# A change to a kernel

A Trainium2 kernel in raw Bass. Each change is traced through the code before it is run; then its result is given, and at the end why.

## The inputs

From the reference program:

~~~python
kernel_name = 'mk_lm_tower_d1_tok_ids1024_r4_3a3f6a'
~~~

The reference program's inputs, by name, type and shape:

~~~text
x: int32 [4, 512]
L0_tok_W: float32 [50257, 256]
L0_attn_Wq: float32 [256, 256]
L0_attn_bq: float32 [256]
L0_attn_Wk: float32 [256, 256]
L0_attn_bk: float32 [256]
L0_attn_Wv: float32 [256, 256]
L0_attn_bv: float32 [256]
L0_attn_Wo: float32 [256, 256]
L0_attn_bo: float32 [256]
L0_ffn_W_qkv: float32 [256, 768]
L0_ffn_b_qkv: float32 [768]
L0_ffn_W_gate: float32 [256, 8]
L0_ffn_b_gate: float32 [8]
L0_ffn_W_experts: float32 [8, 256, 256]
L0_ffn_b_experts: float32 [8, 256]
~~~

## The kernel

This version passes the check below. Parts that the changes do not touch are left out, as marked.

~~~python
from contextlib import ExitStack
import numpy as np
import concourse.bass as bass
from concourse import mybir
F32 = mybir.dt.float32
BF16 = mybir.dt.bfloat16
I32 = mybir.dt.int32
U32 = mybir.dt.uint32
ALU = mybir.AluOpType
ACT = mybir.ActivationFunctionType
AX = mybir.AxisListType
P = 128
B = 4
T = 512
NT = T // P
D = 256
NC = D // P
H = 16
HD = D // H
G = 4
GH = H // G
E = 8
TOP_K = 2
PARTS = 3
# ... lines 25 to 28 left out
KROWS = SHIFT_ROW + 2
VW = 32
VSTRIDE = 20
VCOLS = (H - 1) * VSTRIDE + VW
UNITS = G * NT
# ... lines 34 to 37 left out
LOCAL, FULL = 0, 1
# ... lines 39 to 46 left out
STAGES = ((LOCAL, 0), (LOCAL, 1), (LOCAL, 2), (FULL, 0), (LOCAL, 3), (FULL, 1), (FULL, 2), (FULL, 3))
LAST = len(STAGES) - 1
STAGE = {kb: s for s, kb in enumerate(STAGES)}
# ... lines 50 to 62 left out
HALF_SLOTS = 2 * UNITS
X_STEP = (6, 7)
Q_STEPS = {"first": (9, 10, 11, 12), "second": (10, 11, 14, 16), "later": (9, 11, 13, 15)}
V_STEPS = {"first": (13, 14), "second": (19, 21), LOCAL: (10, 12), FULL: (8, 8, 9, 10)}
# ... lines 67 to 72 stand in the diff
SPARSE = 2
PAIR_TILES = SPARSE * NT
EXPERT_TILES = 2 * PAIR_TILES + E
TILE_JOBS = EXPERT_TILES // 2
# ... lines 77 to 84 left out
def at(b, per_batch, k):
    return b * per_batch + k
# ... lines 87 to 91 left out
V_BEFORE = summed_before([len(V_STEPS[kind]) for kind in (LOCAL, FULL)])
# ... lines 93 to 103 left out
    kind = STAGES[s][0]
# ... lines 105 to 109 left out
    after = STAGES[s + 1][0]
    first, end = (-(-TILES[after] * LEAD[after] * (head - H + j) // LEAD[kind]) for j in (0, 1))
    return [(s + 1, k) for k in range(first, end)]
def gate_step_no(b, k):
    return GATE_STEPS * min(b, SPARSE) + DENSE_GATE_STEPS * max(b - SPARSE, 0) + k
# ... lines 115 to 139 left out
    kind = STAGES[s][0]
# ... lines 141 to 145 left out
def q_step(p):
    return Q_STEPS[("first", "second")[p] if p < 2 else "later"]
def v_step(p):
    return V_STEPS[("first", "second")[p] if p < 2 else STAGES[p][0]]
def prep_jobs(what, b, step):
    jobs = []
    if what in ("local", "full"):
# ... lines 153 to 165 left out
    if what == "experts":
        jobs += [(name, b, i) for name, first in (("xs", 0), ("ex", 2)) for i in range(TILE_JOBS)
                 if step == first + 2 * i]
    if what == "dense":
        jobs += [("dx", b, i) for i in range(DENSE_JOBS) if step == 2 * i]
    return jobs
def half_slot_jobs(s, t):
# ... lines 173 to 178 stand in the diff
        if t % 2 == 1 and output_turned(s, t // 2) is not None:
            jobs.append(("o", output_turned(s, t // 2), 0))
    for what, b, first in PREPS[s]:
        jobs += prep_jobs(what, b, t - first)
    return [job for job in jobs if job[0] not in READ_LATER] + [job for job in jobs if job[0] in READ_LATER]
def all_jobs():
    jobs = []
# ... lines 186 to 188 left out
JOBS = all_jobs()
JOB = {job: n for n, job in enumerate(JOBS)}
def tower(nc, x, tok_w, wq, bq, wk, bk, wv, bv, wo, bo, wqkv, bqkv, wg, bg, wexp, bexp, out):
    with ExitStack() as ctx:
        def sb(name, shape, dt=F32):
            return ctx.enter_context(nc.sbuf_tensor(name, shape, dt))
        def sem(name):
            return ctx.enter_context(nc.semaphore(name))
# ... lines 197 to 200 left out
        xT_local = sb("xT_local", [P, NC, T])
        xT_full = [sb(f"xT_full{k}", [P, NC, T]) for k in (0, 1)]
        AOT = xT_local
        w_q = sb("w_q", [P, NC, D])
        w_k = sb("w_k", [P, NC, D])
        w_v = sb("w_v", [P, NC, D])
        w_o = sb("w_o", [P, NC, D])
# ... lines 208 to 220 stand in the diff
        rest = sb("rest", [P, 2, T])
        QS = [sb(f"QS{k}", [P, H, T], BF16) for k in (0, 1)]
        KS = [sb(f"KS{k}", [P, H, T], BF16) for k in (0, 1)]
        VS = [sb(f"VS{k}", [P, NT, VCOLS]) for k in range(3)]
        prob = sb("prob", [P, 2, GH, T])
        prob_local = prob[:, :, :, :].rearrange("p s i (a w) -> p s a i w", a=2)
        OT = sb("OT", [P, T])
        AO = sb("AO", [P, NT, D])
# ... lines 229 to 236 left out
        ident_bf = sb("ident_bf", [P, P], BF16)
# ... lines 238 to 248 left out
        logit = sb("logit", [P, NT, E])
        neg_top = sb("neg_top", [P, NT])
        gexp = sb("gexp", [P, NT, E])
        gden = sb("gden", [P, NT])
# ... lines 253 to 262 stand in the diff
        comb = [sb(f"comb{k}", [P, NT, E]) for k in (0, 1)]
        sel = sb("sel", [P, PAIR_TILES, E], BF16)
        pick = sb("pick", [P, PAIR_TILES, TOP_K, E])
        picked = sb("picked", [P, PAIR_TILES, TOP_K, E])
        weight = sb("weight", [P, PAIR_TILES, TOP_K])
# ... lines 268 to 276 left out
        earlier = sb("earlier", [P, E, E])
# ... lines 278 to 286 left out
        SC = [ctx.enter_context(nc.psum_tensor(f"SC{i}", [P, T], F32)) for i in (0, 1)]
        ST = [ctx.enter_context(nc.psum_tensor(f"ST{i}", [P, T], F32)) for i in range(3)]
        OB = ctx.enter_context(nc.psum_tensor("OB", [P, T], F32))
# ... lines 290 to 295 left out
        s_w = sem("qkv_weights_loaded")
        s_w2 = sem("other_weights_loaded")
        s_const = sem("constants_set")
        s_zero = sem("zeros_set")
        s_ones = sem("ones_set")
# ... lines 301 to 306 left out
        s_xn = sem("xn")
# ... lines 308 to 314 left out
        s_v_ps = sem("v_in_psum")
        s_v = sem("v")
# ... lines 317 to 329 left out
        s_pv = sem("unit_times_v")
        s_OT = sem("OT")
# ... lines 332 to 337 stand in the diff
        s_wo_ps = sem("projected")
        s_h2 = sem("h2")
        s_gs = sem("gate_steps")
        s_gexp = sem("gate_exp")
        s_comb = sem("comb")
        s_comb_parts = sem("comb_parts")
        s_bias_parts = sem("expert_bias_parts")
        s_bias_stack = sem("expert_bias_stacked")
        s_comb_ps = sem("comb_turned")
        s_combT = sem("combT")
# ... lines 348 to 358 left out
        s_xsT = sem("xsT")
# ... lines 360 to 365 left out
        s_dense = sem("dense_output_added")
# ... lines 367 to 373 stand in the diff
        block = ctx.enter_context(nc.Block())
        def bank_of(job):
            return R[JOB[job] % 2]
        def xT_of(p):
            kind, b = STAGES[p]
            return xT_local if kind == LOCAL else xT_full[b % 2]
# ... lines 380 to 389 left out
        def stack(queue, p, m, third, of_k, written, groups=(0, 2)):
# ... lines 391 to 395 left out
            heads = slice(8 * m + GH * groups[0], 8 * m + GH * groups[1])
            part = scratch[p][2 * m + of_k][:, :, n, :].rearrange("r a n t -> r a (n t)")
            first, second = (product[of_k] for product in PRODUCTS[third])
            src = part[:, first:second + 1:second - first] if first < second else \
                part[:, first:first + 1].to_broadcast([HD, 2, part.shape[-1]])
            queue.dma_start((QS, KS)[of_k][p % 2][third:SHIFT_ROW:THIRDS, heads, :].rearrange("r n t -> r (n t)"), src)\
                .then_inc(s_stacked[p % 2][m] if p > 0 else s_first[2 * m + groups[0]], 16)
        @block.sync
        def _(sp):
            sp.dma_start(ids[:, :], x).then_inc(s_ids, 16)
            for dst, src in ((w_q, wq), (w_k, wk), (w_v, wv)):
                sp.dma_start(dst[:, :, :], src.rearrange("(c p) n -> p c n", p=P)).then_inc(s_w, 16)
# ... lines 408 to 427 stand in the diff
                        sp.wait_ge(s_part, at(p, 4, i + 1))
# ... lines 429 to 463 left out
                            load_weights(b, e)
# ... lines 465 to 471 stand in the diff
                if i == 0:
# ... lines 473 to 476 left out
                sp.dma_start(xs[i % X_RING][:, :, :],
# ... lines 478 to 532 left out
        def _(pool):
# ... lines 534 to 547 left out
            pool.wait_ge(s_zero, 6)
# ... lines 549 to 556 left out
            def expert_constants():
                pool.iota(tile_int[:, :], [[1, EXPERT_TILES]], base=0, channel_multiplier=0).then_inc(s_iota, 1)
# ... lines 559 to 564 stand in the diff
                pool.wait_ge(s_no, 3)
                pool.tensor_scalar(tile_slot[:, :], tile_no[:, :], float(P), None, ALU.mult).then_inc(s_no, 1)
                pool.affine_select(out=tri[:, :], in_=ones_bf[:, :], compare_op=ALU.is_gt, fill=0.0, base=0,
                                   pattern=[[1, P]], channel_multiplier=-1).then_inc(s_no, 1)
            def sort_rows(n):
# ... lines 570 to 573 left out
                pool.indirect_dma_start(
                    x_sorted, bass.IndirectOffsetOnAxis(ap=slots[:, b * NT + t, k:k + 1].bitcast(U32), axis=0),
                    xn_of(STAGE[FULL, b])[:, t, :], None).then_inc(s_sorted[b], 16)
# ... lines 577 to 600 left out
            def inv_std(p):
                pool.wait_ge(s_mv, at(p, 2, 2))
                pool.tensor_tensor(var_eps[:, :], var[:, :], eps[:, :], ALU.add).then_inc(s_eps, 1)
                pool.wait_ge(s_eps, p + 1)
                pool.tensor_tensor(rstd[:, :], var_eps[:, :], minus_half[:, :], ALU.pow).then_inc(s_rstd, 1)
                if p >= 2:
                    pool.wait_ge(s_rstd, p + 1)
                    pool.tensor_tensor(offset[:, :], neg_mean[:, :], rstd[:, :], ALU.mult).then_inc(s_offset, 1)
            def third_part(p, i):
# ... lines 610 to 620 stand in the diff
                pool.affine_select(out=own, in_=own, compare_op=ALU.is_ge, fill=0.0, base=0,
                                   pattern=[[0, GH], [1, P]], channel_multiplier=-1).then_inc(s_masked, 1)
            def split_biases():
                pool.wait_ge(s_w2, 16 * OTHER_LOADS)
                pool.tensor_copy(bias_parts[:, 0, :], exp_bias).then_inc(s_bias_parts, 1)
# ... lines 626 to 629 left out
                pool.tensor_copy(bias_parts[:, 1, :], bias_rest).then_inc(s_bias_parts, 1)
# ... lines 631 to 650 left out
            def add_attention(b, g):
                pool.wait_ge(s_norm, G * STAGE[FULL, b] + g + 1)
# ... lines 653 to 657 left out
                pool.tensor_tensor(rows, rows, AF[:, :, columns], ALU.add).then_inc(s_yadd, 1)
            def prep(what, b, step):
                if what in ("local", "full"):
                    p = STAGE[(LOCAL, FULL)[what == "full"], b]
                    if step == (3 if p == 1 else 1):
                        inv_std(p)
# ... lines 664 to 671 stand in the diff
                    for n in range(PAIR_TILES * TOP_K):
                        if step == SCATTER_STEP + n:
# ... lines 674 to 682 left out
            for t in range(START_SLOTS):
# ... lines 684 to 691 left out
                if t == 16:
                    pool.wait_ge(s_w, 16 * QK_LOADS)
            for s in range(len(STAGES)):
                kind, b = STAGES[s]
                for u in range(UNITS):
                    if kind == LOCAL:
# ... lines 698 to 703 stand in the diff
                        if s >= STAGE[LOCAL, B - 1]:
                            pool.wait_ge(s_st_ps, begun(s, t))
# ... lines 706 to 708 left out
                    if group is not None and group < G * LAST and STAGES[group // G][0] == FULL:
# ... lines 710 to 713 left out
        def _(act):
# ... lines 715 to 724 left out
            def norm_apply(p, t):
# ... lines 726 to 729 left out
                act.activation(xn_of(p)[:, t, :], h[:, b * NT + t, :], ACT.Identity, bias=offset[:, t:t + 1],
                               scale=rstd[:, t:t + 1]).then_inc(s_xn, 1)
            def copy_x(p, c):
                kind, b = STAGES[p]
                act.wait_ge(s_x_ps, at(p, NC, c + 1))
                if kind == FULL and b > 1:
                    act.wait_ge(s_qk_ps, at(STAGE[FULL, b - 2], 4, 4))
                    act.wait_ge(s_v_ps, V_BEFORE[STAGE[FULL, b - 2] + 1])
                if kind == LOCAL and b == 3:
                    act.wait_ge(s_wo_ps, at(1, 2, 2))
# ... lines 740 to 745 stand in the diff
                    act.wait_ge(s_qk_ps, at(STAGE[LOCAL, b // 2 + 2], 4, 4))
                else:
                    act.wait_ge(s_wo_ps, at(b, 2, 0))
                act.copy(AOT[:, c, :], bank_of(("ao", b, c))[:, :]).then_inc(s_ao, 1)
            def copy_sorted(i):
# ... lines 751 to 753 left out
                act.copy(xsT[i % 2][:, :], bank_of(("xs", 0, i))[:, :]).then_inc(s_xsT, 1)
            def copy_shift(group):
# ... lines 756 to 758 left out
                turned = bank_of(("shift", group, 0))[:, :].bitcast(BF16)
                act.copy(shiftT[:, :], turned[0:2 * GH * NT, 0:P]).then_inc(s_shT, 1)
# ... lines 761 to 765 left out
            def exps(s, u, e):
# ... lines 767 to 775 left out
                src = ST[n % 3]
                if kind == FULL:
                    act.activation(prob[:, u % 2, e, :], src[:, :], ACT.Exp, scale=SCALE).then_inc(s_prob, 1)
# ... lines 779 to 783 left out
            def prep(what, b, step):
                if what in ("local", "full"):
                    p = STAGE[(LOCAL, FULL)[what == "full"], b]
                    if step in (3, 4) and p >= 2:
                        norm_apply(p, 2 * (step - 3))
                        norm_apply(p, 2 * (step - 3) + 1)
                    for c in range(NC):
                        if step == X_STEP[c]:
                            copy_x(p, c)
                    if what == "full" and step == GATE_STEP + 1:
                        act.wait_ge(s_gs, gate_step_no(b, 6))
                        act.activation(gexp[:, :, :], logit[:, :, :], ACT.Exp).then_inc(s_gexp, 1)
                    for i in range(4):
                        if step == q_step(p)[i] + (1 if p == 0 else 2):
                            second_part(p, i)
                    for i in range(4):
                        if step == q_step(p)[i]:
                            first_part(p, i)
                    if what == "full" and step == COMB_STEP:
                        act.wait_ge(s_comb_ps, b + 1)
# ... lines 804 to 810 stand in the diff
                            copy_AO(b, c)
# ... lines 812 to 815 left out
            act.wait_ge(s_zero, 2)
            act.activation(first_exp[:, :], eps[:, :], ACT.Exp)
            act.wait_ge(s_w, 16 * QK_LOADS)
# ... lines 819 to 852 left out
        def _(dve):
# ... lines 854 to 860 left out
            def mean_var(p):
# ... lines 862 to 873 left out
                dve.scalar_tensor_tensor(out=var[:, :], in0=var[:, :], scalar=1.0 / D, in1=apart[:, :],
                                         op0=ALU.mult, op1=ALU.add).then_inc(s_mv, 1)
            def norm_apply(p, t):
# ... lines 877 to 881 left out
                dve.tensor_scalar(xn_of(p)[:, t, :], h[:, b * NT + t, :], neg_mean[:, t:t + 1], rstd[:, t:t + 1],
                                  ALU.add, ALU.mult).then_inc(s_xn, 1)
            def leave_rest(p, i):
# ... lines 885 to 888 left out
                dve.scalar_tensor_tensor(out=rest[:, i % 2, :], in0=bank_of(("q", p, i))[:, :],
# ... lines 890 to 908 stand in the diff
                head, i = k // n, k % n
                r = ROWS_BEFORE[s] + k
                own_max, bank = neg_max[s % 2], SC[r % 2]
                dve.wait_ge(s_sc_ps, r + 1)
                if kind == FULL:
                    dve.tensor_reduce(own_max[:, i, head:head + 1], bank[:, :], AX.X, ALU.max,
                                      negate=True).then_inc(s_max, 1)
                elif i == 0:
                    for w in (0, 1):
                        first, last = window_columns(w)
                        dve.tensor_reduce(own_max[:, w, head:head + 1], bank[:, first:last], AX.X, ALU.max,
                                          negate=True).then_inc(s_max, 1)
# ... lines 921 to 941 left out
            def normalise(group):
# ... lines 943 to 948 left out
                dve.reciprocal(rden[:, :, :], o[:, :, :, HD]).then_inc(s_rden, 1)
                dve.wait_ge(s_rden, group + 1)
                attention_before(s, g)
                dst = (AO, AF)[kind][:, :, g * GH * HD:(g + 1) * GH * HD]
# ... lines 953 to 955 left out
            def add_projected(b, j):
                dve.wait_ge(s_hb, at(b, NT, NT))
                dve.wait_ge(s_wo_ps, at(b, 2, j + 1))
                rows = h[:, b * NT + 2 * j:b * NT + 2 * j + 2, :]
                dve.tensor_tensor(rows, bank_of(("wo", b, j))[:, :].rearrange("p (t n) -> p t n", t=2), rows,
                                  ALU.add).then_inc(s_h2, 1)
            def gate_step(b, ins, k):
                ins.then_inc(s_gs, 1)
                dve.wait_ge(s_gs, gate_step_no(b, k))
            def gate_logits(b):
                dve.wait_ge(s_gs, gate_step_no(b, NT))
                gate_step(b, dve.tensor_reduce(neg_top[:, :], logit[:, :, :], AX.X, ALU.max, negate=True), 5)
                gate_step(b, dve.tensor_tensor(logit[:, :, :], logit[:, :, :],
                                               neg_top[:, :].unsqueeze(2).to_broadcast([P, NT, E]), ALU.add), 6)
            def gate_weights(b, quarter):
                by_e = gexp[:, :, :].unsqueeze(3).to_broadcast([P, NT, E, E])
                by_j = gexp[:, :, :].unsqueeze(2).to_broadcast([P, NT, E, E])
                if quarter == 0:
                    dve.wait_ge(s_gexp, b + 1)
                    gate_step(b, dve.tensor_reduce(gden[:, :], gexp[:, :, :], AX.X, ALU.add), 7)
                    dve.reciprocal(grec[:, :], gden[:, :])
                    dve.tensor_tensor(above[:, :, :, :], by_j, by_e, ALU.is_gt)
                if quarter == 1:
                    gate_step(b, dve.tensor_tensor(equal[:, :, :, :], by_j, by_e, ALU.is_equal), 8)
                    gate_step(b, dve.tensor_tensor(equal[:, :, :, :], equal[:, :, :, :],
                                                   before[:, :, :].unsqueeze(1).to_broadcast([P, NT, E, E]),
                                                   ALU.mult), 9)
                if quarter == 2:
                    gate_step(b, dve.tensor_tensor(above[:, :, :, :], above[:, :, :, :], equal[:, :, :, :],
                                                   ALU.add), 10)
                    gate_step(b, dve.tensor_reduce(rank[:, :, :], above[:, :, :, :], AX.X, ALU.add), 11)
                if quarter == 3:
                    gate_step(b, dve.scalar_tensor_tensor(out=chosen[:, :, :], in0=rank[:, :, :],
                                                          scalar=TOP_K - 0.5, in1=gexp[:, :, :], op0=ALU.is_lt,
                                                          op1=ALU.mult), 12)
                    dve.tensor_tensor(comb[b % 2][:, :, :], chosen[:, :, :],
                                      grec[:, :].unsqueeze(2).to_broadcast([P, NT, E]), ALU.mult).then_inc(s_comb, 1)
                if quarter == 4 and b < SPARSE:
                    tiles = slice(b * NT, (b + 1) * NT)
                    dve.wait_ge(s_comb, b + 1)
                    dve.tensor_scalar(sel[:, tiles, :], rank[:, :, :], TOP_K - 0.5, None, ALU.is_lt).then_inc(s_sel, 1)
                    for k in range(TOP_K):
                        gate_step(b, dve.tensor_scalar(pick[:, tiles, k, :], rank[:, :, :], float(k), None,
                                                       ALU.is_equal), 13 + k)
                    gate_step(b, dve.tensor_tensor(picked[:, tiles, :, :], pick[:, tiles, :, :],
                                                   comb[b % 2][:, :, :].unsqueeze(2).to_broadcast([P, NT, TOP_K, E]),
                                                   ALU.mult), 15)
                    gate_step(b, dve.tensor_reduce(weight[:, tiles, :], picked[:, tiles, :, :], AX.X, ALU.add), 16)
            def route_step(ins, k):
                ins.then_inc(s_route, 1)
                dve.wait_ge(s_route, k)
            def expert_blocks():
                dve.wait_ge(s_route_ps, 1)
                dve.wait_ge(s_no, 5)
                cols = bank_of(("route", 0, 0))[:, 0:(PAIR_TILES + 1) * E].rearrange("p (t e) -> p t e", e=E)
                route_step(dve.tensor_tensor(
                    over[:, :, :], cols[:, PAIR_TILES, :].unsqueeze(2).to_broadcast([P, E, BLOCKS]),
# ... lines 1013 to 1061 left out
            def add_outputs(b, t):
# ... lines 1063 to 1067 left out
                for k in range(TOP_K):
                    if k > 0:
                        dve.wait_ge(s_moe, 2 * n + k)
                    dve.scalar_tensor_tensor(out=rows, in0=y[n % len(y)][:, k, :],
                                             scalar=weight[:, n, k:k + 1], in1=rows,
                                             op0=ALU.mult, op1=ALU.add).then_inc(s_moe, 1)
            def prep(what, b, step):
                if what in ("local", "full"):
                    p = STAGE[(LOCAL, FULL)[what == "full"], b]
# ... lines 1077 to 1079 left out
                    if step == 1:
                        mean_var(p)
                    if step in (3, 4) and p < 2:
# ... lines 1083 to 1090 stand in the diff
                        if what == "full" and step == GATE_STEP + 3 + 2 * quarter:
                            gate_weights(b, quarter)
# ... lines 1093 to 1105 left out
            def half_slot(s, t, rows):
                for name, of, i in half_slot_jobs(s, t - 1):
                    if name == "q":
# ... lines 1109 to 1114 stand in the diff
                        keep_outputs(i)
                    if name == "dx":
                        add_expert(of, i)
# ... lines 1118 to 1123 left out
            def set_ones(k):
                dve.memset(KS[k][SHIFT_ROW:KROWS, :, :].bitcast(F32), TWO_ONES).then_inc(s_ones, 1)
            for k in range(2):
                set_ones(k)
            for t in range(START_SLOTS):
                half_slot(START, t, first_rows(t))
                if t == VS_ONES:
                    for v in VS:
# ... lines 1132 to 1137 stand in the diff
                    quarters = [rows[i * len(rows) // 4:(i + 1) * len(rows) // 4] for i in range(4)]
                    for step in quarters[0]:
# ... lines 1140 to 1149 left out
            dve.tensor_tensor(rows, rows, AF[:, :, columns], ALU.add).then_inc(s_yadd, 1)
        @block.tensor
        def _(pe):
            def claim(job):
                n = JOB[job]
                if n >= 2:
                    name, of, i = JOBS[n - 2]
                    if name == "shift":
# ... lines 1158 to 1163 stand in the diff
                        pe.wait_ge(s_rest, at(of, 4, i + 1))
                    if name == "v":
                        pe.wait_ge(s_v, V_BEFORE[of] + i + 1)
                        if STAGES[of][0] == FULL:
                            pe.wait_ge(s_gs, gate_step_no(STAGES[of][1], i + 1))
                    if name == "ao":
                        pe.wait_ge(s_ao, at(of, NC, i + 1))
                    if name == "wo":
                        pe.wait_ge(s_h2, at(of, 2, i + 1))
                    if name == "comb":
                        pe.wait_ge(s_combT, of + 1)
                    if name == "eb":
                        pe.wait_ge(s_yb, at(of, 2, i + 1))
                    if name == "route":
                        pe.wait_ge(s_route, 5)
                    if name == "xs":
                        pe.wait_ge(s_xsT, i + 1)
                    if name == "ex":
                        pe.wait_ge(s_ys, i + 1)
                    if name == "dx":
                        pe.wait_ge(s_dense, at(of - SPARSE, NT * E, 2 * (i + 1)))
                return bank_of(job)
# ... lines 1186 to 1188 left out
            def turn_x(p, c):
                bank = claim(("x", p, c))
                for t in range(NT):
                    pe.wait_ge(s_xn, at(p, NT, t + 1))
                    mm = pe.transpose(bank[:, t * P:(t + 1) * P], xn_of(p)[:, t, c * P:(c + 1) * P], ident[:, :])
                mm.then_inc(s_x_ps, 1)
            def project_qk(p, i, between):
# ... lines 1196 to 1199 left out
                for c in range(NC):
# ... lines 1201 to 1204 left out
                    mm = pe.matmul(bank[:, :], w, xT_of(p)[:, c, :], start=(c == 0), stop=(c == NC - 1))
                mm.then_inc(s_qk_ps, 1)
            def project_v(p, j, between):
                kind = STAGES[p][0]
                bank = claim(("v", p, j))
                if kind == FULL:
                    pe.wait_ge(s_xT, at(p, NC, NC))
                for t in (j,) if kind == FULL else (2 * j, 2 * j + 1):
                    if t == 2 * j + 1:
                        between()
                    for c in range(NC):
                        w = w_v[:, c, :] if kind == LOCAL else w_qkv[:, c, 2 * D:3 * D + E]
                        first = t % 2 * D if kind == LOCAL else 0
                        mm = pe.matmul(bank[:, first:first + w.shape[-1]], xT_of(p)[:, c, t * P:(t + 1) * P], w,
                                       start=(c == 0), stop=(c == NC - 1))
                mm.then_inc(s_v_ps, 1)
# ... lines 1221 to 1239 stand in the diff
                for t in range(NT):
                    mm = pe.transpose(bank[:, t * P:(t + 1) * P], AO[:, t, c * P:(c + 1) * P], ident[:, :])
                mm.then_inc(s_ao_ps, 1)
            def project_out(b, j, between):
                bank = claim(("wo", b, j))
                pe.wait_ge(s_ao, at(b, NC, NC))
                for t in (2 * j, 2 * j + 1):
                    if t == 2 * j + 1:
                        between()
                    for c in range(NC):
                        mm = pe.matmul(bank[:, (t % 2) * D:(t % 2 + 1) * D], AOT[:, c, t * P:(t + 1) * P], w_o[:, c, :],
                                       start=(c == 0), stop=(c == NC - 1))
                mm.then_inc(s_wo_ps, 1)
            def count_rows():
                bank = claim(("route", 0, 0))
# ... lines 1255 to 1259 left out
                for t in range(PAIR_TILES):
                    mm = pe.matmul(cols[:, t + 1:, :], ones_bf[:, :],
# ... lines 1262 to 1286 left out
            def dense_expert(b, i, between):
# ... lines 1288 to 1291 left out
                for t in (first, first + 1):
                    if t == first + 1:
                        between()
                    for c in range(NC):
                        mm = pe.matmul(bank[:, t % 2 * D:(t % 2 + 1) * D], xT_full[b % 2][:, c, t * P:(t + 1) * P],
                                       w_exp[n % W_RING][:, c, :], start=(c == 0), stop=(c == NC - 1))
                mm.then_inc(s_ex_ps, 1)
            def turn_shift(group):
                turned = claim(("shift", group, 0))[:, :].bitcast(BF16)
# ... lines 1301 to 1303 left out
            def turn_O(group):
                bank = claim(("o", group, 0))
                pe.wait_ge(s_OT, group + 1)
                for t in range(NT):
                    mm = pe.transpose(bank[:, t * P:(t + 1) * P], OT[:, t * P:(t + 1) * P], ident[:, :])
                mm.then_inc(s_OT_ps, 1)
            def half_slot(s, t, rows):
# ... lines 1311 to 1314 left out
                for n, (name, of, i) in enumerate(half_slot_jobs(s, t)):
                    if n == 2:
                        between()
                    if name == "shift":
# ... lines 1319 to 1324 stand in the diff
                        project_qk(of, i, between)
                    if name == "v":
                        project_v(of, i, between)
                    if name == "ao":
                        turn_AO(of, i)
# ... lines 1330 to 1443 left out
def kernel(**inputs):
# ... lines 1445 to 1448 left out
    for name in _INS:
# ... lines 1450 to 1454 left out
        args.append(nc.dram_tensor(f"in_{name}", a.shape, mybir.dt.from_np(a.dtype), kind="ExternalInput").ap())
# ... lines 1456 to 1459 left out
~~~

## The check

Each version is built for the chip and then run in the instruction-level simulator with its race detector on. The run must end, and the outputs must be finite and agree with the reference within bounds. A version can fail by a data race, a semaphore race, a deadlock, NaN or inf, wrong values, a read of memory that it has not written, or a refusal by the build. The simulator fills memory that was never written with NaN and refuses most reads of bytes that still belong to an earlier tile.

## Change 1, to the kernel above

~~~diff
--- before.py
+++ after.py
@@ -67,6 +67,9 @@
 GATE_STEP, COMB_STEP, EB_STEP = 10, 22, (25, 27)
 SPLIT_STEP = 20
 BIAS_PRODUCTS = ((0, 0), (0, 1), (0, 2), (1, 0), (1, 1), (2, 0))
+BIAS_ROWS = E + 1
+STACK_ROWS = len(BIAS_PRODUCTS) * E + PARTS
+BO_SLOT = 5
 AO_STEP, WO_STEP = (2, 6), (8, 9)
 GATE_STEPS, DENSE_GATE_STEPS = 16, 12
 READ_LATER = ("q", "ex", "dx", "o", "eb", "route")
@@ -173,6 +176,8 @@
     if s > START and t < 0:
         s, t = s - 1, (START_SLOTS if s == 0 else HALF_SLOTS) + t
     jobs = [("shift", 0, 0)] if s == START and t == START_SHIFT else []
+    if (s, t) == (0, 1):
+        jobs.append(("bo", 0, 0))
     if s > START:
         if t % 2 == shift_half(s, t // 2) and shift_turned(s, t // 2) is not None:
             jobs.append(("shift", shift_turned(s, t // 2), 0))
@@ -208,13 +213,14 @@
         w_qkv = sb("w_qkv", [P, NC, 3 * D + E])
         w_exp = [w_q, w_k, w_v] + [sb(f"w_exp{k}", [P, NC, D]) for k in range(W_RING - 3)]
         xs = [sb(f"xs{k}", [P, 2, D]) for k in range(X_RING)]
-        exp_bias, bias_rest = (xs[k][0:E, 0, :] for k in (1, 2))
-        bias_parts = xs[0][0:E, :, :].bitcast(BF16).rearrange("e j n -> e (j n)")[:, 0:PARTS * D]\
+        exp_bias, bias_rest = (xs[k][0:BIAS_ROWS, 0, :] for k in (1, 2))
+        bias_parts = xs[0][0:BIAS_ROWS, :, :].bitcast(BF16).rearrange("e j n -> e (j n)")[:, 0:PARTS * D]\
             .rearrange("e (a n) -> e a n", a=PARTS)
         xsT = [sb(f"xsT{k}", [P, 2 * NC * P]) for k in (0, 1)]
         ys = [sb(f"ys{k}", [P, 2, D]) for k in range(Y_RING)]
         qk_bias = [sb(f"qk_bias{k}", [P, 2, NC]) for k in (0, 1)]
-        v_bias = [sb(f"v_bias{k}", [P, D]) for k in (0, 1)]
+        bv_cols = sb("bv_cols", [P, NC])
+        bv_wide = xsT[1][:, 0:NC * P].rearrange("p (c m) -> p c m", c=NC)
         o_bias = sb("o_bias", [P, D])
         gate_bias = sb("gate_bias", [P, E])
         parts = sb("parts", [P, 4, PARTS, T], BF16)
@@ -253,10 +259,12 @@
         grec = sb("grec", [P, NT])
         above = sb("above", [P, NT, E, E])
         equal = sb("equal", [P, NT, E, E])
-        comb_parts = sb("comb_parts", [P, NT, len(BIAS_PRODUCTS), E], BF16)
+        comb_stack = sb("comb_stack", [P, NT, STACK_ROWS], BF16)
+        comb_ones = comb_stack[:, :, STACK_ROWS - PARTS:STACK_ROWS]
+        comb_parts = comb_stack[:, :, 0:STACK_ROWS - PARTS].rearrange("p t (n e) -> p t n e", e=E)
         comb_rest = sb("comb_rest", [P, NT, E])
-        combT = sb("combT", [len(BIAS_PRODUCTS) * E, T], BF16)
-        bias_stack = sb("bias_stack", [len(BIAS_PRODUCTS) * E, D], BF16)
+        combT = sb("combT", [STACK_ROWS, T], BF16)
+        bias_stack = sb("bias_stack", [STACK_ROWS, D], BF16)
         before = sb("before", [P, E, E])
         rank = sb("rank", [P, NT, E])
         chosen = sb("chosen", [P, NT, E])
@@ -332,6 +340,9 @@
         s_OT_ps = sem("OT_turned")
         s_rden = sem("reciprocals")
         s_norm = sem("group_normalised")
+        s_bv = sem("bv_widened")
+        s_bo_ps = sem("bv_projected")
+        s_bo = sem("bo_complete")
         s_hb = sem("bo_added")
         s_ao_ps = sem("AO_turned")
         s_ao = sem("AOT")
@@ -367,7 +378,7 @@
         s_w_dense = [sem(f"dense_weights{k}") for k in range(W_RING)]
         s_yadd = sem("attention_added")
         s_out = sem("output_written")
-        QK_LOADS, OTHER_LOADS = 9, 10
+        QK_LOADS, OTHER_LOADS = 8, 12
         STACK_PIECES = 2 * THIRDS
         STACK_LOADS = 16 * STACK_PIECES
         STACK_SLOT = 2
@@ -408,20 +419,20 @@
             for j, src in enumerate((bq, bk)):
                 for c in range(NC):
                     sp.dma_start(qk_bias[LOCAL][:, j, c:c + 1], src[c * P:(c + 1) * P].unsqueeze(1)).then_inc(s_w, 16)
-            for dst, src in ((v_bias[LOCAL], bv), (o_bias, bo)):
-                sp.dma_start(dst[:, :], src.rearrange("(a n) -> a n", a=1).to_broadcast([P, D])).then_inc(s_w, 16)
+            sp.dma_start(o_bias[:, :], bo.rearrange("(a n) -> a n", a=1).to_broadcast([P, D])).then_inc(s_w, 16)
             sp.wait_ge(s_rows[0], 16 * NT)
             sp.dma_start(w_o[:, :, :], wo.rearrange("(c p) n -> p c n", p=P)).then_inc(s_w2, 16)
+            for c in range(NC):
+                sp.dma_start(bv_cols[:, c:c + 1], bv[c * P:(c + 1) * P].unsqueeze(1)).then_inc(s_w2, 16)
             sp.dma_start(w_qkv[:, :, 0:3 * D], wqkv.rearrange("(c p) n -> p c n", p=P)).then_inc(s_w2, 16)
             sp.dma_start(w_qkv[:, :, 3 * D:3 * D + E], wg.rearrange("(c p) n -> p c n", p=P)).then_inc(s_w2, 16)
             for j in range(2):
                 for c in range(NC):
                     sp.dma_start(qk_bias[FULL][:, j, c:c + 1], bqkv[j * D + c * P:j * D + (c + 1) * P].unsqueeze(1))\
                         .then_inc(s_w2, 16)
-            sp.dma_start(v_bias[FULL][:, :], bqkv[2 * D:3 * D].rearrange("(a n) -> a n", a=1).to_broadcast([P, D]))\
-                .then_inc(s_w2, 16)
             sp.dma_start(gate_bias[:, :], bg.rearrange("(a n) -> a n", a=1).to_broadcast([P, E])).then_inc(s_w2, 16)
-            sp.dma_start(exp_bias, bexp).then_inc(s_w2, 16)
+            sp.dma_start(exp_bias[0:E, :], bexp).then_inc(s_w2, 16)
+            sp.dma_start(exp_bias[E:BIAS_ROWS, :], bqkv[2 * D:3 * D].rearrange("(a n) -> a n", a=1)).then_inc(s_w2, 16)
             def write_parts(p, m):
                 for i in (2 * m, 2 * m + 1):
                     for a, s_part in enumerate((s_part1, s_part2, s_part3)):
@@ -465,7 +476,10 @@
             def stack_biases():
                 sp.wait_ge(s_bias_parts, 4)
                 for n, (_, a) in enumerate(BIAS_PRODUCTS):
-                    sp.dma_start(bias_stack[n * E:(n + 1) * E, :], bias_parts[:, a, :]).then_inc(s_bias_stack, 16)
+                    sp.dma_start(bias_stack[n * E:(n + 1) * E, :], bias_parts[0:E, a, :]).then_inc(s_bias_stack, 16)
+                for a in range(PARTS):
+                    n = STACK_ROWS - PARTS + a
+                    sp.dma_start(bias_stack[n:n + 1, :], bias_parts[E:BIAS_ROWS, a, :]).then_inc(s_bias_stack, 16)
             def zero_sorted(j):
                 sp.dma_start(x_sorted[j * P:(j + 1) * P, :], ys[0][:, 0, :]).then_inc(s_filled, 16)
             def load_sorted(i):
@@ -559,6 +573,7 @@
                 pool.iota(row_int[:, :], [[0, 1]], base=0, channel_multiplier=1).then_inc(s_iota, 1)
                 pool.memset(ys[0][:, 0, :], 0.0).then_inc(s_iota, 1)
                 pool.memset(ones_bf[:, :], 1.0).then_inc(s_no, 1)
+                pool.memset(comb_ones, 1.0).then_inc(s_zero, 1)
                 pool.wait_ge(s_iota, 3)
                 pool.tensor_copy(tile_no[:, :], tile_int[:, :]).then_inc(s_no, 1)
                 pool.tensor_copy(row_no[:, :], row_int[:, :]).then_inc(s_no, 1)
@@ -610,11 +625,12 @@
                 pool.wait_ge(s_part2, at(p, 4, i + 1))
                 pool.tensor_tensor(parts[:, i, 2, :], rest[:, i % 2, :], parts[:, i, 1, :],
                                    ALU.subtract).then_inc(s_part3, 1)
-            def add_bo(b):
-                pool.wait_ge(s_xn, at(STAGE[LOCAL, b], NT, NT))
-                for t in range(NT):
-                    pool.tensor_tensor(h[:, b * NT + t, :], h[:, b * NT + t, :], o_bias[:, :], ALU.add)\
-                        .then_inc(s_hb, 1)
+            def add_bo(n):
+                if n == 0:
+                    pool.wait_ge(s_bo, 1)
+                if n % NT == 0:
+                    pool.wait_ge(s_xn, at(STAGE[LOCAL, n // NT], NT, NT))
+                pool.tensor_tensor(h[:, n, :], h[:, n, :], o_bias[:, :], ALU.add).then_inc(s_hb, 1)
             def mask(s, u):
                 pool.wait_ge(s_prob, SCORES_BEFORE[s] + BANKS[LOCAL] * (u + 1))
                 own = prob_local[:, u % 2, u // 2 % 2, :, 0:P]
@@ -664,8 +680,9 @@
                     for i in range(4):
                         if step == q_step(p)[i] + 3:
                             third_part(p, i)
-                    if what == "local" and step == (24 if p == 0 else q_step(p)[3] + 4):
-                        add_bo(b)
+                    if what == "local" and p > 1 and step == q_step(p)[3] + 4:
+                        for t in range(NT):
+                            add_bo(b * NT + t)
                     if what == "full" and step == SPLIT_STEP:
                         split_comb(b)
                 if what == "route":
@@ -698,6 +715,8 @@
                         mask(s, u)
                     if (s, u) == (0, 4):
                         gather(3)
+                    if s == 0 and BO_SLOT <= u < BO_SLOT + 2 * NT:
+                        add_bo(u - BO_SLOT)
                     if (s, u) == (0, 12):
                         split_biases()
                     for t in (2 * u, 2 * u + 1):
@@ -740,6 +759,17 @@
                 elif kind == LOCAL and b > 0:
                     act.wait_ge(s_qk_ps, at(p, 4, 0))
                 act.copy(xT_of(p)[:, c, :], bank_of(("x", p, c))[:, :]).then_inc(s_xT, 1)
+            def store_v(p, j):
+                kind = STAGES[p][0]
+                act.wait_ge(s_v_ps, V_BEFORE[p] + j + 1)
+                if p == 0:
+                    act.wait_ge(s_ones, 5)
+                if p >= 3:
+                    act.wait_ge(s_pv, UNITS * (p - 2))
+                bank, tiles = bank_of(("v", p, j)), 1 if kind == FULL else 2
+                heads = VS[p % 3][:, tiles * j:tiles * (j + 1), 0:H * VSTRIDE].rearrange("p t (n v) -> p t n v", n=H)
+                act.copy(heads[:, :, :, 0:HD],
+                         bank[:, 0:tiles * D].rearrange("p (t n d) -> p t n d", t=tiles, n=H)).then_inc(s_v, 1)
             def copy_AO(b, c):
                 act.wait_ge(s_ao_ps, at(b, NC, c + 1))
                 if b in (0, 2):
@@ -804,7 +834,10 @@
                         if b > 0:
                             act.wait_ge(s_eb_ps, at(b, 2, 0))
                         turned = bank_of(("comb", b, 0))[:, :].bitcast(BF16)
-                        act.copy(combT[:, :], turned[0:len(BIAS_PRODUCTS) * E, 0:T]).then_inc(s_combT, 1)
+                        act.copy(combT[:, :], turned[0:STACK_ROWS, 0:T]).then_inc(s_combT, 1)
+                    for j, first in enumerate(v_step(p)):
+                        if step == first:
+                            store_v(p, j)
                 if what == "out":
                     for c in range(NC):
                         if step == AO_STEP[c]:
@@ -890,19 +923,14 @@
                                          scalar=qk_bias[kind][:, i % 2, i // 2:i // 2 + 1],
                                          in1=parts[:, i, 0, :], op0=ALU.add, op1=ALU.subtract)\
                     .then_inc(s_rest, 1)
-            def store_v(p, j):
-                kind = STAGES[p][0]
+            def store_logits(p, j):
                 dve.wait_ge(s_v_ps, V_BEFORE[p] + j + 1)
-                if p >= 3:
-                    dve.wait_ge(s_pv, UNITS * (p - 2))
-                bank, tiles = bank_of(("v", p, j)), 1 if kind == FULL else 2
-                heads = VS[p % 3][:, tiles * j:tiles * (j + 1), 0:H * VSTRIDE].rearrange("p t (n v) -> p t n v", n=H)
-                dve.tensor_tensor(heads[:, :, :, 0:HD],
-                                  bank[:, 0:tiles * D].rearrange("p (t n d) -> p t n d", t=tiles, n=H),
-                                  v_bias[kind][:, :].rearrange("p (o n d) -> p o n d", o=1, n=H)
-                                  .to_broadcast([P, tiles, H, HD]), ALU.add).then_inc(s_v, 1)
-                if kind == FULL:
-                    dve.tensor_tensor(logit[:, j, :], bank[:, D:D + E], gate_bias[:, :], ALU.add).then_inc(s_gs, 1)
+                dve.tensor_tensor(logit[:, j, :], bank_of(("v", p, j))[:, D:D + E], gate_bias[:, :], ALU.add)\
+                    .then_inc(s_gs, 1)
+            def complete_bo():
+                dve.wait_ge(s_w, 16 * QK_LOADS)
+                dve.wait_ge(s_bo_ps, 1)
+                dve.tensor_tensor(o_bias[:, :], bank_of(("bo", 0, 0))[:, 0:D], o_bias[:, :], ALU.add).then_inc(s_bo, 1)
             def maxima(s, k):
                 kind = STAGES[s][0]
                 n = TILES[kind]
@@ -1083,8 +1111,8 @@
                         norm_apply(p, 2 * (step - 3))
                         norm_apply(p, 2 * (step - 3) + 1)
                     for j, first in enumerate(v_step(p)):
-                        if step == first:
-                            store_v(p, j)
+                        if what == "full" and step == first:
+                            store_logits(p, j)
                     if what == "full" and step == GATE_STEP:
                         gate_logits(b)
                     for quarter in range(5):
@@ -1109,6 +1137,8 @@
                         leave_rest(of, i)
                     if name == "o":
                         normalise(of)
+                    if name == "bo":
+                        complete_bo()
                     if name == "eb":
                         add_biases(of, i)
                     if name == "ex":
@@ -1132,6 +1162,7 @@
                         dve.memset(v[:, :, :], 1.0).then_inc(s_ones, 1)
                     dve.wait_ge(s_ones, 5)
             dve.wait_ge(s_w2, 16 * OTHER_LOADS)
+            dve.tensor_copy(bv_wide, bv_cols[:, :].unsqueeze(2).to_broadcast([P, NC, P])).then_inc(s_bv, 1)
             for s in range(len(STAGES)):
                 for u in range(UNITS):
                     rows = rows_beside(s, u)
@@ -1158,6 +1189,8 @@
                         pe.wait_ge(s_shT, of + 1)
                     if name == "o":
                         pe.wait_ge(s_norm, of + 1)
+                    if name == "bo":
+                        pe.wait_ge(s_bo, 1)
                     if name == "x":
                         pe.wait_ge(s_xT, at(of, NC, i + 1))
                     if name == "q":
@@ -1221,19 +1254,26 @@
             def turn_comb(b):
                 turned = claim(("comb", b, 0))[:, :].bitcast(BF16)
                 pe.wait_ge(s_comb_parts, at(b, 4, 4))
+                if b == 0:
+                    pe.wait_ge(s_zero, 7)
                 for t in range(NT):
-                    mm = pe.transpose(turned[0:len(BIAS_PRODUCTS) * E, t * P:(t + 1) * P],
-                                      comb_parts[:, t, :, :].rearrange("p n e -> p (n e)"), ident_bf[:, :])
+                    mm = pe.transpose(turned[0:STACK_ROWS, t * P:(t + 1) * P], comb_stack[:, t, :], ident_bf[:, :])
                 mm.then_inc(s_comb_ps, 1)
             def expert_bias(b, j):
                 bank = claim(("eb", b, j))
                 pe.wait_ge(s_combT, b + 1)
                 if b == 0:
-                    pe.wait_ge(s_bias_stack, 16 * len(BIAS_PRODUCTS))
+                    pe.wait_ge(s_bias_stack, 16 * (len(BIAS_PRODUCTS) + PARTS))
                 for t in (2 * j, 2 * j + 1):
                     mm = pe.matmul(bank[:, (t % 2) * D:(t % 2 + 1) * D], combT[:, t * P:(t + 1) * P], bias_stack[:, :],
                                    start=True, stop=True)
                 mm.then_inc(s_eb_ps, 1)
+            def project_bv():
+                bank = claim(("bo", 0, 0))
+                pe.wait_ge(s_bv, 1)
+                for c in range(NC):
+                    mm = pe.matmul(bank[:, 0:D], bv_wide[:, c, :], w_o[:, c, :], start=(c == 0), stop=(c == NC - 1))
+                mm.then_inc(s_bo_ps, 1)
             def turn_AO(b, c):
                 bank = claim(("ao", b, c))
                 pe.wait_ge(s_norm, G * STAGE[LOCAL, b] + 2 * (c + 1))
@@ -1319,6 +1359,8 @@
                         turn_shift(of)
                     if name == "o":
                         turn_O(of)
+                    if name == "bo":
+                        project_bv()
                     if name == "x":
                         turn_x(of, i)
                     if name == "q":
~~~

### Trace

1. The diff, hunk by hunk.
   - Constants: `BIAS_ROWS` = 9, `STACK_ROWS` = 6·8+3 = 51, `BO_SLOT` = 5.
   - Job ("bo",0,0) is added at (0,1), on an R bank.
   - `exp_bias`, `bias_rest`, `bias_parts` grow to 9 partitions of xs[1], xs[2], xs[0]. `v_bias` goes; `bv_cols` and `bv_wide` (on xsT[1]) come.
   - `comb_stack` [P,4,51] holds `comb_parts` and `comb_ones`; `combT` and `bias_stack` get 51 rows.
   - New semaphores are s_bv, s_bo_ps, s_bo. `QK_LOADS` = 8, `OTHER_LOADS` = 12.
   - SP loads and `stack_biases` change. Pool sets `comb_ones` and calls `add_bo(n)` per tile.
   - `store_v` moves to ScalarE; VectorE keeps `store_logits` and gains `complete_bo` and the `bv_wide` copy.
   - TensorE: claim for "bo", `turn_comb`, `expert_bias`, `project_bv`.

2. Arithmetic. Does V without its bias give the same result? The ones columns of VS supply the denominator in `dve.reciprocal(rden..., o[:, :, :, HD])`, so normalised weights sum to 1 and the bias may be added afterwards. LOCAL output goes through w_o, hence bo + bv·wo. FULL output is added to the rows by `add_attention`, so its bias is added directly, through the extra stack rows. Both are exact identities.

3. Load counts. s_w: three weights + four qk_bias columns + o_bias = 8. s_w2: w_o 1, bv_cols 2, w_qkv 1, wg 1, qk_bias 4, gate_bias 1, exp_bias 2 = 12. Both match the constants.

4. Bias stack. Product rows are 0..47; the three extra DMAs write rows 48, 49, 50 from `bias_parts[E:BIAS_ROWS, a, :]`. There are 9 DMAs, and PE waits for 16·(6+3) = 144. Nine rows of 768 bf16 fit in xs[0]'s 1024. The ones columns multiply the three parts of the bias, whose sum is the fp32 value. Can `load_sorted(0)` overwrite xs[0] too soon? Its own waits are left out, but sorted rows need the route counts. PE issues those after `expert_bias(0, j)` has waited for 144, if the route job follows both FULL preparations, as its use of both batches' `sel` requires. The chain orders it.

5. `comb_stack`. Each tile starts at 102·t bytes, a multiple of the 2-byte element, which the Trainium skill's SBUF page allows. The transpose gives [51,128] bf16 with even, contiguous runs from 4-byte boundaries: the safe form. `comb_ones` is written once by `pool.memset(comb_ones, 1.0).then_inc(s_zero, 1)`, and `split_comb` writes only columns 0..47. PE waits for s_zero ≥ 7. Pool already waits for 6 before this; whether 6 is the whole earlier count is in left-out lines. The printed wait agrees with 7. Later batches keep the ones.

6. `bv_wide`. VectorE waits for s_w2 = 192, then writes xsT[1][:, 0:256] and raises s_bv. PE waits for s_bv, which also covers w_o. With lhsT[k,m] = bv[k] for every m, two chunks give bv·wo on all 128 partitions. A later ScalarE `copy_sorted(1)` writes xsT[1] only after a much later PE result, hence after this matmul.

7. `complete_bo`. VectorE handles jobs of slot t−1 in slot t, so it runs at (0,2). It waits for s_w = 128 and s_bo_ps, reads the bank, updates o_bias and raises s_bo. A job two numbers later waits for s_bo. Does the job order strand PE? "bo" is missing from `READ_LATER`, so it stands early in its slot. At (0,1) the LOCAL preparation has not reached `X_STEP` 6 unless it began before the stage, and outputs of stage 0 are hardly ready; two further claims in that slot are not shown. The bank parity shift is handled everywhere by `R[JOB[job] % 2]`.

8. `add_bo`. Pool reaches n=0 at u=5, well after (0,2); n=4 at u=9 waits for s_xn = 8; n=7 comes at u=12. Could n=4 precede pool's own `inv_std(1)`? V steps 19 and 21 must fit in 32 half slots, so the preparation's offset is at most about 10; step 3 is then at t ≤ 13, u ≤ 6, before u=9. `inv_std` thus precedes. Batches 2 and 3 have p = 2 and 4, both covered by `p > 1`.

9. `store_v` on ScalarE. VS memsets: two KS increments plus three VS make 5, and `act.wait_ge(s_ones, 5)` at p=0 covers all three buffers. Reuse at p ≥ 3 keeps the s_pv wait. The output is fp32 SBUF and the input PSUM, both legal. FULL slots: v0, v1 at step 8, v2 then q0 at 9, v3 at 10. ScalarE at step 9 first waits for q0, which takes the bank of v1, already stored at step 8; then it stores v2. PE's v3 waits for that store. No cycle there. LOCAL 10, 12 sits between q 9, 11, 13 likewise.

10. Bank release. After FULL v, PE waits `s_v` and `pe.wait_ge(s_gs, gate_step_no(STAGES[of][1], i + 1))`. Both readers have finished before reuse, so no write races a read. `gate_logits` still waits for NT increments.

11. Two readers of one bank. ScalarE reads columns 0:256 and VectorE 256:264 of the same FULL v bank, each gated by s_v_ps; nothing orders them against each other. The Trainium skill's PSUM page says two engines on one bank × quadrant collide on silicon, reads against reads included. This is a real hardware hazard. As a data race it needs a write; both are reads of disjoint bytes. Whether the simulator's detector reports a read-read pair is not settled by the code, so this stays the chief risk.

12. `v_bias` has no remaining printed reader. SBUF falls by about 2 KiB against small additions.

13. Weighing. Counts, shapes, writers and release waits agree. The riskiest new access is the ScalarE read of the v bank beside VectorE's logit read; its reuse is closed by the s_v and s_gs waits in `claim`, while the simultaneous reads remain exposed only to a bank-conflict check. Next come the unseen s_zero count and slot (0,1). The forecast is that the version passes, with a bank conflict as the likeliest alternative.

Verdict before the run: it passes the check (chance of passing: 68 in 100).

### Result

The version failed with a data race.

~~~text
PsumBankConflict: PSUM bank conflict (core 0): DVE READ(R1) and the earlier Activation READ(R1) both use PSUM bank 7, partitions 0-31, and nothing orders them: the earlier instruction is Activation instruction #117 and engine DVE is only synchronized with Activation instructions through #115.
Prior Instruction I-1895 : ACT TensorCopy wait:S[unit_times_v]>=16 out=[dt.float32@VS0_set:[[1328, 128], [20, 16], [1, 16]]] in=[dt.float32@R1_set:[[512, 128], [1, 256]]]  update:S[v]++1
Current Instruction I-3441 : DVE TensorTensor wait:S[v_in_psum]>=7 out=[dt.float32@logit_set:[[32, 128], [1, 8]]] in=[dt.float32@R1_set+256:[[512, 128], [1, 8]], dt.float32@gate_bias_set:[[8, 128], [1, 8]]] op=AluOpType.add  update:S[gate_steps]++1
~~~

## Trying a fix

Step 11 found this hazard. `PsumBankConflict` names DVE's read of R1 (I-3441, the logit add, columns 256 to 263) and ScalarE's I-1895 (#117, columns 0 to 255). DVE waits only for `v_in_psum` ≥ 7, the first FULL tile, and is synchronized through #115. Moving `store_v` caused it; `s_v` must order them.

~~~diff
--- before.py
+++ after.py
@@ -824,4 +824,7 @@
                         act.wait_ge(s_gs, gate_step_no(b, 6))
                         act.activation(gexp[:, :, :], logit[:, :, :], ACT.Exp).then_inc(s_gexp, 1)
+                    for j, first in enumerate(v_step(p)):
+                        if step == first:
+                            store_v(p, j)
                     for i in range(4):
                         if step == q_step(p)[i] + (1 if p == 0 else 2):
@@ -836,7 +839,4 @@
                         turned = bank_of(("comb", b, 0))[:, :].bitcast(BF16)
                         act.copy(combT[:, :], turned[0:STACK_ROWS, 0:T]).then_inc(s_combT, 1)
-                    for j, first in enumerate(v_step(p)):
-                        if step == first:
-                            store_v(p, j)
                 if what == "out":
                     for c in range(NC):
@@ -926,4 +926,5 @@
             def store_logits(p, j):
                 dve.wait_ge(s_v_ps, V_BEFORE[p] + j + 1)
+                dve.wait_ge(s_v, V_BEFORE[p] + j + 1)
                 dve.tensor_tensor(logit[:, j, :], bank_of(("v", p, j))[:, D:D + E], gate_bias[:, :], ALU.add)\
                     .then_inc(s_gs, 1)
~~~

`s_v` rises when the ScalarE copy of the same tile completes, so the logit read follows it for all four tiles of every FULL stage. The added wait could close a cycle at FULL step 9: with an "o" job between v2 and q0, q0 claims v2's bank while ScalarE waits for q0 first. Storing V before the q parts removes that. Left-out slot loops, the `s_zero` count and the "bo" slot remain the risks; passing is likelier than not. Chance of passing: 77 in 100.

The patched version passed the check.

The run confirms that the added `s_v` wait clears the conflict; the patched version was not run on a chip. It is a cure: the forbidden overlap of the two reads is given up, and `store_v` stays on ScalarE. The older `s_v_ps` wait in `store_logits` is kept beside it. The try blames the added wait for a possible cycle at FULL step 9, but that cycle would not need it: `claim` already makes TensorE wait for `s_v` of v2, and in change 1 ScalarE raises it only after its q parts. Moving `store_v` ahead of the q parts answers this possible cycle, which rests on the left-out `PREPS`; no run tested that hunk alone.

## Why change 1 failed

The deciding rule is in the Trainium skill's PSUM page: two engines may not use one bank and quadrant at once, reads against reads and disjoint columns included. Before the change both reads stood on VectorE, one after the other. A chip is at risk too: the page measured error 1004 and mostly wrong data for ScalarE and VectorE reads that overlap in time. This kernel on a chip was not run.

The trace in hindsight. Step 11 found the exact pair and the chip rule and kept them as the chief risk, but weakened them with "As a data race it needs a write; both are reads of disjoint bytes." The check reports such a pair without any write. The same `s_v_ps` threshold on both engines, with no wait of VectorE on `s_v`, showed the failure before the run. Step 13 then forecast a pass over an open fault.

Step 10 is right that reuse is guarded by `s_v` and `s_gs`, but those waits hold TensorE only. They could not close step 11.

Step 9 concludes "No cycle there" from q0 taking the bank of v1. That holds if no job stands between v2 and q0. `half_slot_jobs` can put an "o" job there, and whether it does depends on the left-out `PREPS`. The failing run stopped at the first FULL tile, so it could not settle this. The patched version stores v2 first and no longer depends on it.

Step 8 bounds the preparation's offset at "about 10" without a printed `PREPS`; that estimate was not established. The patched version leaves `add_bo` and its slots as they were and passes.

To carry over. When a change moves one of two reads of a PSUM bank and quadrant to another engine, look for waits that order one reader after the other, directly or through other engines. A shared wait on the producer, or TensorE's wait before reuse, does not order them, and disjoint columns do not excuse the overlap.
